# A change to a kernel

A Trainium2 kernel in Tile. Each change is traced through the code before it is run; then its result is given, and at the end why.

## The inputs

From the reference program:

~~~python
kernel_name = 'mk_prb_d1_jaxref_r4_f0e1e1'
~~~

The reference program's inputs, by name, type and shape:

~~~text
L0_attn_query: float32 [2, 2048, 256]
L0_attn_Wq: float32 [256, 256]
L0_attn_bq: float32 [256]
L0_attn_Wk: float32 [256, 256]
L0_attn_bk: float32 [256]
L0_attn_Wv: float32 [256, 256]
L0_attn_bv: float32 [256]
L0_attn_Wo: float32 [256, 256]
L0_attn_bo: float32 [256]
L0_attn_gq: float32 [256]
L0_attn_betaq: float32 [256]
L0_attn_gk: float32 [256]
L0_attn_betak: float32 [256]
L0_attn_gv: float32 [256]
L0_attn_betav: float32 [256]
L0_attn_go: float32 [256]
L0_attn_betao: float32 [256]
L0_attn_scale: float32 []
L0_ffn_router_w: float32 [8, 256]
L0_ffn_up_proj: float32 [8, 256, 512]
L0_ffn_down_proj: float32 [8, 256, 256]
~~~

## The kernel

This version passes the check below. Parts that the changes do not touch are left out, as marked.

~~~python
from contextlib import ExitStack
import numpy as np
import concourse.bass as bass
import concourse.tile as tile
from concourse import mybir
from concourse._compat import with_exitstack
F16 = mybir.dt.float16
F32 = mybir.dt.float32
F8 = mybir.dt.float8e4
F32R = mybir.dt.float32r
I32 = mybir.dt.int32
U8 = mybir.dt.uint8
AF = mybir.ActivationFunctionType
ALU = mybir.AluOpType
AX = mybir.AxisListType
PE = mybir.EngineType.PE
POOL = mybir.EngineType.Pool
SP = mybir.EngineType.SP
B, N, D = 2, 2048, 256
HEADS = 16
DH = D // HEADS
E = 8
P = 128
TB = 512
NT = TB // P
NBLK = N // TB
NM = N // P
KD = D // P
TOK = B * N
TILES = TOK // P
BLOCKS = TOK // TB
EPS = 1e-5
WQ = 3 * D + E
CAP = TOK + P
ROWS = E * CAP + P
ROW = D + 16
AHEAD = 8
SHARE = 1
NOWHERE = float(1 << 20)
FFN_TILES = 2 * TOK // P + E - 1
FIRST = 5
FULL = (2 * FIRST * TB - E * (P - 1) + P - 1) // P
STAGES = ((0, FULL), (FULL, FFN_TILES))
COVERED = FULL + (TOK // P + E - 1) - (TOK - E * (P - 1) + P - 1) // P
LAST_ROOT = FIRST * NT + NT - 1
NEAR = [-15, -8, -4, -2, -1, 0, 1, 2, 4, 8, 15]
def position_bias():
    d = np.abs(np.arange(N)[:, None] - np.arange(N)[None, :]).astype(np.float32)
    bias = np.maximum(np.ceil(np.log2(np.float32(N - 1) / (d + np.float32(1.0)))), 0.0)
    return bias + DH // 2
def shape_constants():
    bias = position_bias()
    tiles = bias.reshape(NM, P, NM, P)
    near = np.zeros((P, len(NEAR), P))
    for n, dist in enumerate(NEAR):
        m = max(0, -dist)
        near[:, n] = tiles[m, :, m + dist, :]
    far = np.zeros((P, 3, NM, N))
    for m in range(NM):
        for q in range(NM):
            if q - m in NEAR:
                continue
            t = tiles[m, :, q, :]
            base = t[P // 2, P // 2]
            d = t - base
            far[0, 0, m, q * P : (q + 1) * P] = base
            far[0, 1, m, q * P : (q + 1) * P] = d[0]
            far[0, 2, m, q * P : (q + 1) * P] = d[-1]
            assert not d[1:-1].any()
    coarse = np.zeros((P, N // 2))
    form = np.zeros((P, P))
    for h in range(2):
        at = h * P // 2
        coarse[at : at + 3 * NM] = far[0].reshape(3 * NM, N)[:, h * N // 2 : (h + 1) * N // 2]
        form[:, at + NM - 1] = 1
        form[0, at + 2 * NM - 1] = 1
        form[-1, at + 3 * NM - 1] = 1
    p = np.arange(P)[:, None]
    heads = p // DH == np.arange(P)[None, :] // DH
    upper = p < np.arange(P)[None, :]
    half = np.zeros((P, P))
    half[:NM] = -0.5
    parts = [
        near.reshape(P, -1),
        coarse,
        form,
        heads,
        np.eye(P),
        upper,
        np.ones((P, P)),
        half,
        np.tile(np.arange(E, 0, -1), (P, NT)),
        np.tile(np.arange(E) * CAP, (P, 1)),
        np.tile(np.arange(FFN_TILES) * P, (P, 1)),
        np.tile(np.arange(FFN_TILES), (P, 1)),
    ]
    out = np.concatenate(parts, axis=1).astype(np.float16)
    assert (out.astype(np.float64) == np.concatenate(parts, axis=1)).all()
    return out, np.cumsum([0] + [a.shape[1] for a in parts])
CONSTS, CUTS = shape_constants()
def shape_numbers():
    p = np.arange(P)[:, None]
    return np.concatenate([np.eye(P), p + P * np.arange(TILES)[None, :]], axis=1).astype(np.float32)
NUMBERS = shape_numbers()
@with_exitstack
def spiking_attention_moe(
# ... lines 107 to 109 left out
    wqkv: bass.AP,
    wo: bass.AP,
    vec: bass.AP,
    scale: bass.AP,
    up: bass.AP,
    down: bass.AP,
    consts: bass.AP,
    numbers: bass.AP,
    out: bass.AP,
):
    nc = tc.nc
    pinned = []
    class InOrder:
        def __init__(self, engine):
            self.engine = engine
        def __getattr__(self, name):
            call = getattr(self.engine, name)
            if not callable(call):
                return call
            return lambda *a, **k: tc.keep_in_program_order(call(*a, **k)) if pinned else call(*a, **k)
    act, dve, pe = (InOrder(e) if n in () else e for n, e in (("act", nc.scalar), ("dve", nc.vector), ("pe", nc.tensor)))
    cp = ctx.enter_context(tc.tile_pool(name="const", bufs=1))
    dr = ctx.enter_context(tc.tile_pool(name="dram", bufs=1, space=bass.MemoryType.DRAM))
    wk = ctx.enter_context(tc.tile_pool(name="work", bufs=2))
    weights_scope, qkv_scope, start_scope, early_scope = (ExitStack() for _ in range(4))
    wp = weights_scope.enter_context(tc.tile_pool(name="weights", bufs=1, side="right"))
    ps = ctx.enter_context(tc.tile_pool(name="ps", bufs=1, space=bass.MemoryType.PSUM))
    xp = qkv_scope.enter_context(tc.tile_pool(name="x", bufs=1, side="right"))
    sp = start_scope.enter_context(tc.tile_pool(name="start", bufs=1))
    BANKS = {"a": 3, "b": 2, "t": 2}
    def psum(name, kind="t", dtype=F32, cols=512):
        return ps.tile([P, cols], dtype, tag=kind, name=name, bufs=BANKS[kind])
    xs = dr.tile([ROWS, ROW], F32, tag="xs", name="xs")
    planes = dr.tile([2 * TOK, D], F32, tag="planes", name="planes")
    levels = dr.tile([3, 4 * D], F32, tag="levels", name="levels")
    def const(shape, dtype, name):
        return cp.tile(shape, dtype, tag=name, name=name)
    def passing(shape, dtype, name, pool=sp):
        return pool.tile(shape, dtype, tag=name, name=name)
    def tokens(t, i):
        return t[i // NBLK, (i % NBLK) * TB : (i % NBLK + 1) * TB, :].rearrange("(t p) d -> p t d", p=P)
    xb = {}
    def load_x(n, queue=nc.sync):
        xb[n] = xp.tile([P, D], F32, tag="x", name=f"x{n}", bufs=AHEAD)
        b, m = divmod(n, NM)
        queue.dma_start(xb[n], x[b, m * P : (m + 1) * P, :])
# ... lines 156 to 161 left out
    num = const([P, NUMBERS.shape[1]], F32, "num")
# ... lines 163 to 169 left out
    con = const([P, CONSTS.shape[1]], F16, "con")
    for lo, hi in ((CUTS[2], CUTS[-1]), (0, CUTS[2])):
        nc.gpsimd.dma_start(con[:, lo:hi], consts[:, lo:hi])
    sign_o = passing([P, D], F32, "sign_o", xp)
    nc.gpsimd.dma_start(sign_o, vec[:, 7 * D : 8 * D].broadcast_to([P, D]))
    scale_sb = const([P, 1], F32, "scale_sb")
    nc.gpsimd.dma_start(scale_sb, scale.broadcast_to([P, 1]))
    def c16(n):
        return con[:, CUTS[n] : CUTS[n + 1]]
    near = c16(0).rearrange("p (n c) -> p n c", c=P)
    coarse = c16(1)
    form = c16(2)
    heads, ident16, upper, ones16 = c16(3), c16(4), c16(5), c16(6)
    half = c16(7)[: 3 * NM, :]
    rank = c16(8).rearrange("p (t e) -> p t e", e=E)
    first_row, steps, tile_no = c16(9), c16(10), c16(11)
    ident, token = num[:, :P], num[:, P:]
    def filled(shape, value, name, dtype=F32):
        t = const(shape, dtype, name)
        dve.memset(t, value)
        return t
    eps = filled([P, 1], EPS, "eps")
    root = const([P, 1], F32, "root")
    act.activation(root, eps, AF.Sqrt)
    minus_half = filled([P, 1], -0.5, "minus_half")
    halves = filled([P, NT], 0.5, "halves")
    ones_f = filled([P, 2 * E], 1.0, "ones_f")
    ones_r = const([P, P], F32R, "ones_r")
    dve.memset(ones_r.bitcast(F32), 1.0)
    bias_r = const([P, 2 * D], F32R, "bias_r")
    def add_bias(dst, norm, start=False, stop=False):
        at = slice(norm // 2 * P // 4, norm // 2 * P // 4 + 2)
        cols = slice(norm % 2 * D, norm % 2 * D + dst.shape[-1])
        pe.matmul(dst, ones_r[at, :], bias_r[at, cols], start=start, stop=stop)
    counts = [filled([P, 1, E], 0.0, f"counts{u}", F16) for u in range(2)]
    masks = [filled([P, NT - 1 + NT, E], 0.0, f"masks{u}", F16) for u in range(2)]
    def split(hi, lo, src, engine=dve):
        act.copy(hi, src)
        engine.tensor_tensor(lo, src, hi.bitcast(F32), ALU.subtract)
    def signs(dst, gain):
        dve.tensor_scalar(dst, gain, 0.0, 2.0, ALU.is_ge, ALU.mult)
        dve.tensor_scalar(dst, dst, -1.0, None, ALU.add)
    signs(sign, sign)
    signs(sign_o, sign_o)
    def centred(raw, cols, sgn, name):
        junk = xp.tile([P, D], F16, tag="junk", name=f"{name}j", bufs=1)
        mean = xp.tile([P, 1], F32, tag="wmean", name=f"{name}m", bufs=4)
        act.activation(junk, raw[:, cols], AF.Copy, scale=1.0 / D, accum_out=mean)
        dve.scalar_tensor_tensor(
            raw[:, cols], raw[:, cols], mean, sgn, ALU.subtract, ALU.mult
        )
    wo_hi, wo_lo = const([P, KD, D], F32R, "wo_hi"), const([P, KD, D], F32R, "wo_lo")
    def output_weights():
        wo_raw = raws.pop("wo")
        for k in range(KD):
            centred(wo_raw[:, k, :], slice(0, D), sign_o, f"wo{k}")
        split(wo_hi, wo_lo, wo_raw)
# ... lines 227 to 249 left out
        for r, src in enumerate((b_hi, b_lo)):
# ... lines 251 to 257 left out
    def deviation(var, n, name, pool):
        s = wk.tile([P, n], F32, tag=f"s{n}", name=f"{name}c", bufs=4)
# ... lines 260 to 263 left out
        s0 = wk.tile([P, n], F32, tag=f"s0{n}", name=f"{name}a", bufs=4)
        r0 = wk.tile([P, n], F32, tag=f"r0{n}", name=f"{name}b", bufs=4)
        act.activation(s0, var, AF.Sqrt, bias=eps)
        def step():
            dve.reciprocal(r0, s0)
            dve.scalar_tensor_tensor(s, var, EPS, r0, ALU.add, ALU.mult)
            dve.tensor_tensor(s, s, s0, ALU.add)
        return s, step
    def fire(dst, y, norm, s):
        dve.scalar_tensor_tensor(
            dst, level[:, norm * D : (norm + 1) * D], s, y, ALU.mult, ALU.is_le, saturate=False
        )
    def mean_square(dst, y, name):
        junk = wk.tile([P, D], F16, tag="sq", name=name, bufs=1)
        act.activation(junk, y, AF.Square, scale=1.0 / 16, accum_out=dst)
    up_hi, up_lo = (passing([P, E, KD, 2 * D], F32R, n, wp) for n in ("up_hi", "up_lo"))
    dn_hi, dn_lo = (passing([P, E, KD, D], F32R, n, wp) for n in ("dn_hi", "dn_lo"))
    raws = {}
    def load_weights(e, part):
        raw = raws[e, part] = qp.tile([P, 2 * D], F32, tag="eraw", name=f"eraw{e}_{part}", bufs=3)
        if part < KD:
            nc.sync.dma_start(raw, up[e, part * P : (part + 1) * P, :])
        else:
            nc.sync.dma_start(raw.rearrange("p (k f) -> p k f", k=KD), down[e].rearrange("(k p) f -> p k f", p=P))
    def expert_weights(e, part):
        raw = raws.pop((e, part))
        if part < KD:
            hi, lo = up_hi[:, e, part, :], up_lo[:, e, part, :]
        else:
            hi, lo = (w[:, e, :, :].rearrange("p k f -> p (k f)") for w in (dn_hi, dn_lo))
        split(hi, lo, raw, nc.gpsimd if (e * (KD + 1) + part) % 3 < SHARE else dve)
    lgap = const([P, TILES], F32, "lgap")
    st = {}
    def rows_of(i):
        st[i]["rows"] = xp.tile([P, NT, ROW], F32, tag="rows", name=f"rows{i}", bufs=3)
        st[i]["lg"] = xp.tile([P, NT, E], F32, tag="lg", name=f"lg{i}", bufs=2)
    def statistics(n):
        i, t = divmod(n, NT)
        if t == 0:
            st[i] = {"mv": xp.tile([P, NT, 2], F32, tag="mvx", name=f"mvx{i}", bufs=2)}
        s6 = xp.tile([P, dve.BN_STATS_DIM], F32, tag="bn", name=f"bn{n}", bufs=4)
        dve.bn_stats(s6, xb[n])
        dve.bn_aggr(st[i]["mv"][:, t, :], s6)
    def norms(i, lo=0, hi=NT):
        mv, c = st[i]["mv"][:, lo:hi, :], hi - lo
        s, step = deviation(mv[:, :, 1], c, f"rx{i}_{lo}", i * NT >= LAST_ROOT)
        step()
        r = xp.tile([P, NT], F32, tag="rx", name=f"rx{i}_{lo}", bufs=2)
        off = xp.tile([P, NT], F32, tag="off", name=f"off{i}_{lo}", bufs=2)
        dve.tensor_scalar(s, s, 0.5, None, ALU.mult)
        dve.reciprocal(r[:, :c], s)
        dve.scalar_tensor_tensor(off[:, :c], mv[:, :, 0], -1.0, r[:, :c], ALU.mult, ALU.mult)
        for t in range(lo, hi):
            xr[i * NT + t] = r[:, t - lo : t - lo + 1], off[:, t - lo : t - lo + 1]
    xr = {}
    def normed(n):
        i, t = divmod(n, NT)
        if t == 0:
            rows_of(i)
        r, off = xr.pop(n)
        act.activation(st[i]["rows"][:, t, :D], xb.pop(n), AF.Identity, scale=r, bias=off)
    def turned(src, pool, bufs, name):
        pt = psum(f"{name}p", cols=D)
        for k in range(KD):
            pe.transpose(pt[:, k * P : (k + 1) * P], src[:, k * P : (k + 1) * P], ident)
        hi = pool.tile([P, D], F32R, tag="hi", name=f"{name}h", bufs=bufs)
        lo = pool.tile([P, D], F32R, tag="lo", name=f"{name}l", bufs=bufs)
        split(hi, lo, pt)
        return hi, lo
    xT = {}
    def transposed(n):
        i, t = divmod(n, NT)
        xT[n] = turned(st[i]["rows"][:, t, :D], wk, 2, f"xT{n}")
    def products(dst, parts, weights, first):
        (a_hi, a_lo), (w_hi, w_lo) = parts, weights
        todo = []
        for k in range(KD):
            c = slice(k * P, (k + 1) * P)
            todo += [(a_hi[:, c], w_hi(k)), (a_hi[:, c], w_lo(k)), (a_lo[:, c], w_hi(k))]
        for n, (a, w) in enumerate(todo):
            pe.matmul(dst, a, w, start=first and n == 0, stop=n == len(todo) - 1)
    yq = {}
    def project(n):
        i, t = divmod(n, NT)
        a_hi, a_lo = xT.pop(n)
        pa, pb = psum(f"ya{n}", "a"), psum(f"yb{n}", "b")
        wide = 2 * D
        seq = []
        for k in range(KD):
            c = slice(k * P, (k + 1) * P)
            seq += [(a_hi[:, c], wq_hi, k), (a_hi[:, c], wq_lo, k), (a_lo[:, c], wq_hi, k)]
        for m, (a, w, k) in enumerate(seq):
            pe.matmul(pa, a, w[:, k, :wide], start=m == 0, stop=False)
        add_bias(pa, 0, stop=True)
        for m, (a, w, k) in enumerate(seq):
            pe.matmul(pb[:, : WQ - wide], a, w[:, k, wide:], start=m == 0, stop=False)
        add_bias(pb[:, :D], 2, stop=True)
        yq[n] = pa, pb
    kv_sum = {}
    spk = {}
    def squares(n):
        i, t = divmod(n, NT)
        pa, pb = yq[n]
        var = wk.tile([P, 3], F32, tag="var", name=f"var{n}", bufs=4)
        for w in range(3):
            src = pa[:, w * D : (w + 1) * D] if w < 2 else pb[:, :D]
            mean_square(var[:, w : w + 1], src, f"sq{n}_{w}")
        dve.tensor_copy(st[i]["lg"][:, t, :], pb[:, D : D + E])
        devs[n] = deviation(var, 3, f"dv{n}", n >= LAST_ROOT)
    devs = {}
    def spikes(n):
        b, m = divmod(n, NM)
        pa, pb = yq.pop(n)
        s, step = devs.pop(n)
        step()
        q = wk.tile([P, D], F16, tag="q", name=f"q{n}", bufs=2)
        k = wk.tile([P, D], F8, tag="k", name=f"k{n}", bufs=2)
        fire(q, pa[:, :D], 0, s[:, 0:1])
        fire(k, pa[:, D : 2 * D], 1, s[:, 1:2])
        fire(v_sb[b][m], pb[:, :D], 2, s[:, 2:3])
        spk[n] = q, k
    def queries_keys(n):
        i, t = divmod(n, NT)
        b, m = divmod(n, NM)
        q, k = spk.pop(n)
        pq = psum(f"pq{n}", dtype=F16, cols=D)
        for ch in range(KD):
            c = slice(ch * P, (ch + 1) * P)
            pe.transpose(pq[:, c], q[:, c], ident16)
        act.activation(
            qT[b][i % NBLK][:, :, t * P : (t + 1) * P], pq.rearrange("p (k c) -> p k c", k=KD),
            AF.Identity, bias=minus_half, saturate=False,
        )
        if m == 0:
            kv_sum[b] = ps.tile([P, D], F32, tag="kv", name=f"kv{b}", bufs=1)
        for ch in range(KD):
            c = slice(ch * P, (ch + 1) * P)
            pe.matmul(kv_sum[b][:, c], k[:, c], v_sb[b][m][:, c], start=m == 0 and ch == 0, stop=False)
    def apart(ins, group="rows", late=False):
        tc.declare_no_dep(ins.ins, group=group, reason="every row has one writer")
        tc.add_to_no_dep_group(group, ins.ins)
        if late:
            tc.add_to_no_dep_group("late", ins.ins)
    def small_tile(shape, name, i, dtype=F32):
        return wk.tile(shape, dtype, tag=name, name=f"{name}{i}")
    def route(i):
        lg, rows = st[i]["lg"], st[i]["rows"]
        def wide(a):
            return a.unsqueeze(2).broadcast_to([P, NT, E])
        mk = small_tile([P, 2, NT, E], "mk", i, F16)
        top = small_tile([P, 2, NT], "top", i)
        at = small_tile([P, 2, NT], "at", i)
        c = small_tile([P, NT, E], "c", i)
        src = lg
        for u in range(2):
            dve.tensor_reduce(top[:, u], src, AX.X, ALU.max)
            dve.tensor_tensor(c, src, wide(top[:, u]), ALU.is_equal)
            dve.tensor_tensor(c, c, rank, ALU.mult)
            dve.tensor_reduce(at[:, u], c, AX.X, ALU.max)
            dve.tensor_tensor(mk[:, u], rank, wide(at[:, u]), ALU.is_equal)
            if u == 0:
                rest = small_tile([P, NT, E], "rest", i)
                dve.scalar_tensor_tensor(rest, mk[:, 0], -3e38, lg, ALU.mult, ALU.add)
                src = rest
        dve.tensor_tensor(lgap[:, i * NT : (i + 1) * NT], top[:, 1], top[:, 0], ALU.subtract)
        s = st[i]
        s["mk"], s["at"], s["c"], s["got"] = mk, at, c, small_tile([P, E], "got", i)
        m = masks[i % 2][:, NT - 1 :, :]
        dve.tensor_tensor(m, mk[:, 0], mk[:, 1], ALU.add)
        dve.tensor_reduce(s["got"], m.rearrange("p t e -> p e t"), AX.X, ALU.add)
        dve.tensor_copy(rows[:, :, D : D + 1], token[:, i * NT : (i + 1) * NT].unsqueeze(2))
        dve.tensor_copy(rows[:, :, D + 1 :], at[:, 0].unsqueeze(2).broadcast_to([P, NT, ROW - D - 1]))
    def ranks(i):
        mx, was = masks[i % 2], counts[i % 2]
        m = mx[:, NT - 1 :, :]
        pr = psum(f"pr{i}", cols=NT * E)
        pr3 = pr.rearrange("p (t e) -> p t e", e=E)
        pe.matmul(pr3, upper, m, start=True, stop=False)
        for back in range(1, NT):
            pe.matmul(pr3, ones16, mx[:, NT - 1 - back : 2 * NT - 1 - back, :], start=False, stop=False)
        pe.matmul(pr3, ones16, was.broadcast_to([P, NT, E]), start=False, stop=True)
        st[i]["pr"] = pr3
    def slots(i):
        s = st.pop(i)
        rows, mk, c = s["rows"], s["mk"], s["c"]
        was, now = counts[i % 2], counts[(i + 1) % 2]
        dve.tensor_tensor(c, s["pr"], first_row.unsqueeze(1).broadcast_to([P, NT, E]), ALU.add)
        dve.tensor_tensor(now[:, 0, :], was[:, 0, :], s["got"], ALU.add)
        w = small_tile([P, 2, NT, E], "w", i)
        dve.tensor_tensor(w, mk, c.unsqueeze(1).broadcast_to([P, 2, NT, E]), ALU.mult)
        slot = wk.tile([P, 2, NT], I32, tag="slot", name=f"slot{i}", bufs=3)
        with nc.allow_low_precision("whole numbers below 2^24"):
            dve.tensor_reduce(slot, w, AX.X, ALU.add)
        for t in range(NT):
            for u in range(2):
                apart(
                    nc.gpsimd.indirect_dma_start(
                        out=xs,
                        out_offset=bass.IndirectOffsetOnAxis(ap=slot[:, u, t : t + 1], axis=0),
                        in_=rows[:, t, :],
                        in_offset=None,
                    ),
                    late=i >= FIRST,
                )
# ... lines 468 to 470 left out
    def tmp(shape, name, i, dtype=F32):
        return wk.tile(shape, dtype, tag=f"m{name}", name=f"m{name}{i}", bufs=1)
    def count(i):
        pc = psum(f"pc{i}", cols=E)
        pe.matmul(pc, ones16, counts[i % 2][:, 0, :], start=True, stop=True)
        return pc
    def full_tiles(dst, n, i):
        more = tmp([P, E, TOK // P], "more", i, F16)
        dve.tensor_tensor(
            more,
            n.unsqueeze(2).broadcast_to([P, E, TOK // P]),
            steps[:, : TOK // P].unsqueeze(1).broadcast_to([P, E, TOK // P]),
            ALU.is_gt,
        )
        dve.tensor_reduce(dst, more, AX.X, ALU.add)
    def cover(pc):
        n = tmp([P, E], "n", "c")
        dve.tensor_copy(n, pc)
        full_tiles(covered, n, "c")
    def pads(pc):
        pad = xp.tile([P, NT, ROW], F32, tag="rows", name="pad", bufs=3)[:, 0, :]
        dve.memset(pad, 0.0)
        dve.memset(pad[:, D : D + 1], NOWHERE)
        apart(nc.gpsimd.dma_start(xs[E * CAP :, :], pad), late=True)
        ends = const([1, E], I32, "ends")
        dve.tensor_tensor(ends, pc[0:1, :], first_row[0:1, :], ALU.add)
        _, at = nc.values_load_multi_w_load_instructions(
            ends[0:1, :], engines=[POOL], min_val=0, max_val=ROWS - 2 * P,
            skip_runtime_bounds_check_because="an expert has at most TOK tokens",
        )
        for e in range(E):
            apart(nc.gpsimd.dma_start(xs[bass.ds(at[e], P), :], pad), late=True)
    def tile_map(stage, pc):
        lo, hi = STAGES[stage]
        tiles, final = hi - lo, stage == len(STAGES) - 1
        n, left = tmp([P, E], "n", stage), tmp([P, 2 * E], "left", stage)
        upto, jump = tmp([P, 2 * E], "upto", stage), tmp([P, 2 * E + 1], "jump", stage)
        one = slice(0, 1)
        a, b = left[:, :E], left[:, E:]
        dve.tensor_scalar(n, pc, 0.0 if final else -float(P - 1), None, ALU.add)
        full_tiles(b, n, stage)
        dve.tensor_tensor(a, b, covered, ALU.min)
        if stage:
            dve.tensor_tensor(b, b, taken, ALU.subtract)
            dve.tensor_tensor(a, a, taken, ALU.subtract)
            dve.tensor_scalar(a, a, 0.0, None, ALU.max)
        dve.tensor_tensor(b, b, a, ALU.subtract)
        dve.tensor_tensor_scan(upto, ones_f, left, 0.0, ALU.mult, ALU.add)
        past = tmp([P, tiles, 2 * E], "past", stage, F16)
        dve.tensor_tensor(
            past,
            tile_no[:, :tiles].unsqueeze(2).broadcast_to([P, tiles, 2 * E]),
            upto.unsqueeze(1).broadcast_to([P, tiles, 2 * E]),
            ALU.is_ge,
        )
        mark, over = const([P, tiles], F32, f"mark{stage}"), tmp([P, tiles], "over", stage)
        dve.tensor_reduce(mark, past, AX.X, ALU.add)
        dve.tensor_scalar(over, mark, float(E), float(E), ALU.is_ge, ALU.mult)
        dve.tensor_scalar(mark, mark, float(2 * E - 1), None, ALU.min)
        dve.tensor_tensor(mark, over, mark, ALU.subtract)
        dve.tensor_scalar(mark, mark, float(E), None, ALU.add)
        row_i, expert_i = const([1, tiles], I32, f"row{stage}"), const([1, tiles], I32, f"expert{stage}")
        dve.tensor_scalar(expert_i, mark[one], -1.0, float(E), ALU.mult, ALU.add)
        ja, jb = jump[one, :E], jump[one, E : 2 * E]
        dve.memset(jump[one, 2 * E :], float(E * CAP))
        if stage:
            dve.scalar_tensor_tensor(ja, taken[one], float(P), first_row[one], ALU.mult, ALU.add)
        else:
            dve.tensor_copy(ja, first_row[one])
        dve.scalar_tensor_tensor(jb, a[one], float(P), ja, ALU.mult, ALU.add)
        start = tmp([1, 1], "start", stage)
        dve.tensor_copy(start, jump[one, 0:1])
        hop = tmp([1, 2 * E], "hop", stage)
        dve.tensor_tensor(hop, jump[one, 1:], jump[one, : 2 * E], ALU.subtract)
        dve.scalar_tensor_tensor(hop, left[one], -float(P), hop, ALU.mult, ALU.add)
        dve.tensor_tensor(past[one], past[one], hop.unsqueeze(1).broadcast_to([1, tiles, 2 * E]), ALU.mult)
        row = tmp([1, tiles], "row", stage)
        dve.tensor_reduce(row, past[one], AX.X, ALU.add)
        dve.scalar_tensor_tensor(row, row, start, steps[one, :tiles], ALU.add, ALU.add)
        dve.tensor_scalar(row_i, row, float(E * CAP), None, ALU.min)
        if not final:
            dve.tensor_scalar(upto, upto, float(tiles), None, ALU.min)
            dve.tensor_tensor(left[:, 1:], upto[:, 1:], upto[:, : 2 * E - 1], ALU.subtract)
            dve.tensor_copy(left[:, :1], upto[:, :1])
            dve.tensor_tensor(taken, a, b, ALU.add)
        for m in range(tiles):
            c = slice(m, m + 1)
            plan[lo + m] = row_i[0:1, c], mark[:, c]
            of_stage[lo + m] = expert_i, m, tiles
    gates = {}
    def gate_values():
        g1, g2 = const([P, TILES], F32, "g1"), const([P, TILES], F32, "g2")
        act.activation(g2, lgap, AF.Exp)
        dve.tensor_scalar(g1, g2, 1.0, None, ALU.add)
        dve.reciprocal(g1, g1)
        dve.tensor_tensor(g2, g2, g1, ALU.mult)
        gates[0], gates[1] = g1, g2
    sums, kv, sT, zb = {}, {}, {}, {}
    def tile_sums(b):
        pr = psum(f"psum{b}", cols=D)
        wide = P // 2 + 3 * NM
        for m in range(NM):
            pe.matmul(pr[:wide, :], form[:, NM - 1 - m : NM - 1 - m + wide], v_sb[b][m], start=m == 0, stop=m == NM - 1)
        sums[b] = wk.tile([wide, D], F16, tag="sums", name=f"sums{b}", bufs=1)
        act.copy(sums[b], pr[:wide, :])
        def keys_values():
            for ch in range(KD):
                c = slice(ch * P, (ch + 1) * P)
                pe.matmul(kv_sum[b][:, c], half, sums[b][: 3 * NM, c], start=False, stop=ch == KD - 1)
            kv[b] = wk.tile([P, KD, P], F16, tag="kvs", name=f"kvs{b}", bufs=1)
            for ch in range(KD):
                dve.scalar_tensor_tensor(
                    kv[b][:, ch, :], kv_sum[b][:, ch * P : (ch + 1) * P], 2.0, heads, ALU.mult, ALU.mult
                )
        return [keys_values]
    def mix(b, j, ch):
        c = slice(ch * P, (ch + 1) * P)
        po = psum(f"po{b}_{j}_{ch}", "a")
        at = j // 2 * P // 2
# ... lines 590 to 614 left out
        def beyond():
            sT[b, j, ch] = wk.tile([P, TB], F32R, tag="sT", name=f"sT{b}_{j}_{ch}", bufs=3)
            dve.tensor_scalar(sT[b, j, ch], po, scale_sb, 0.5, ALU.mult, ALU.is_ge)
        return [beyond]
    def outward(b, j, h):
# ... lines 620 to 630 left out
        def norm():
            var = wk.tile([P, 2], F32, tag="varo", name=f"varo{i}_{h}")
            for u in range(2):
                mean_square(var[:, u : u + 1], pw[:, u * D : (u + 1) * D], f"sqo{i}_{h}{u}")
            later.append(deviation(var, 2, f"dvo{i}_{h}", False))
        def reach():
            s, step = later.pop()
            step()
            if h == 0:
                zb[i] = const([P, NT, D], F8, f"z{i}") if b == 0 else wk.tile([P, NT, D], F8, tag="z", name=f"z{i}")
            for u in range(2):
                fire(zb[i][:, 2 * h + u, :], pw[:, u * D : (u + 1) * D], 3, s[:, u : u + 1])
        return [norm, reach]
    def attention(b):
        units = [lambda: tile_sums(b), lambda: mix(b, 0, 0), lambda: mix(b, 0, 1)]
        for j in range(1, NBLK + 1):
            if j < NBLK:
                units.append(lambda j=j: mix(b, j, 0))
            units += [lambda j=j, h=h: outward(b, j - 1, h) for h in range(2)]
            if j < NBLK:
                units.append(lambda j=j: mix(b, j, 1))
        under_way = []
        def advance():
            for u in list(under_way):
                u.pop(0)()
                if not u:
                    under_way.remove(u)
        while units or under_way:
            advance()
            if units:
                under_way.append(units.pop(0)())
            yield
    f = {}
    regs = {}
    def ffn_load(n):
        xg = fp.tile([P, ROW], F32, tag="xg", name=f"xg{n}", bufs=4)
        row, mark = plan[n]
        r = nc.values_load(
            row, engines=[SP], min_val=0, max_val=E * CAP,
            skip_runtime_bounds_check_because="the row is clamped",
        )
        load = nc.sync.dma_start(xg, xs[bass.ds(r, P), :]).ins
        tc.add_to_no_dep_group("rows", load)
        if n < FULL:
            tc.declare_no_dep(load, group="late", reason="the first stage's rows are full")
        f[n] = {"xg": xg, "mark": mark}
    def ffn_turn(n):
        xg = f[n].pop("xg")
        f[n]["xT"] = turned(xg[:, :D], fp, 3, f"gT{n}")
        to = fp.tile([P, 1], F32, tag="to", name=f"to{n}", bufs=4)
        dest = fp.tile([P, 1], I32, tag="dest", name=f"dest{n}", bufs=6)
        dve.tensor_scalar(to, xg[:, D + 1 : D + 2], f[n].pop("mark"), float(TOK), ALU.not_equal, ALU.mult)
        dve.tensor_tensor(dest, to, xg[:, D : D + 1], ALU.add)
        f[n]["dest"] = dest
    def expert_of(n):
        if n not in regs:
            src, m, tiles = of_stage[n]
            hi = min(m + 8, tiles)
            _, vals = nc.values_load_multi_w_load_instructions(
                src[0:1, m:hi], engines=[PE], min_val=0, max_val=E - 1,
                skip_runtime_bounds_check_because="the expert is clamped",
            )
            regs.update({n + d: v for d, v in enumerate(vals)})
        return regs[n]
    def picked(w, e, k):
        return w[:, bass.ds(e, 1), k, :].rearrange("p a f -> p (a f)")
    def ffn_up(n):
        e = expert_of(n)
        ph = psum(f"ph{n}", "a")
        products(
            ph, f[n].pop("xT"),
            (lambda k: picked(up_hi, e, k), lambda k: picked(up_lo, e, k)), True,
        )
        hid = fp.tile([P, D], F32, tag="hid", name=f"hid{n}", bufs=2)
        act.activation(hid, ph[:, :D], AF.Silu)
        dve.tensor_tensor(hid, hid, ph[:, D:], ALU.mult)
        f[n]["hid"] = hid
    def ffn_turn2(n):
        f[n]["hT"] = turned(f[n].pop("hid"), fp, 3, f"hT{n}")
    def ffn_down(n):
        e = expert_of(n)
        pd = psum(f"pd{n}", "b", cols=D)
        products(
            pd, f[n].pop("hT"),
            (lambda k: picked(dn_hi, e, k), lambda k: picked(dn_lo, e, k)), True,
        )
        y = fp.tile([P, D], F32, tag="y", name=f"y{n}", bufs=4)
        act.copy(y, pd)
        apart(
            nc.gpsimd.indirect_dma_start(
                out=planes,
                out_offset=bass.IndirectOffsetOnAxis(ap=f.pop(n)["dest"][:, 0:1], axis=0),
                in_=y,
                in_offset=None,
                bounds_check=2 * TOK - 1,
                oob_is_err=False,
            ),
            "planes",
        )
    def experts():
        for n in range(3):
            ffn_load(n)
        ffn_turn(0)
        ffn_turn(1)
        ffn_up(0)
        for n in range(FFN_TILES):
            if n + 3 < FFN_TILES:
                ffn_load(n + 3)
            if n + 2 < FFN_TILES:
                ffn_turn(n + 2)
            if n + 1 < FFN_TILES:
                ffn_up(n + 1)
            ffn_turn2(n)
            if n:
                ffn_down(n - 1)
            yield n
        ffn_down(FFN_TILES - 1)
    xz = {}
    def reload_x(i, pool):
        xz[i] = pool.tile([P, NT, D], F32, tag=f"xz{i}", name=f"xz{i}", bufs=1)
        nc.sync.dma_start(xz[i], tokens(x, i))
    for n in range(NT):
        statistics(n)
# ... lines 754 to 760 left out
    for k in range(KD):
        for n in range(3):
            centred(w_raw[:, k, :], slice(n * D, (n + 1) * D), sign[:, n * D : (n + 1) * D], f"w{k}{n}")
        split(wq_hi[:, k, :], wq_lo[:, k, :], w_raw[:, k, :])
    start_scope.close()
    qp = early_scope.enter_context(tc.tile_pool(name="early", bufs=1, reuse_waits="tile"))
    v_sb = [
        [(qp if b == 0 else cp).tile([P, D], F8, tag=f"v{b}_{m}", name=f"v{b}_{m}") for m in range(NM)]
        for b in range(B)
    ]
    qT = [
        [
            (qp if b == 0 else cp).tile([P, KD, TB], F8, tag=f"qT{b}_{j}", name=f"qT{b}_{j}")
            for j in range(NBLK)
        ]
        for b in range(B)
    ]
    weight_parts = [(e, part) for e in range(E) for part in range(KD + 1)]
    early = FIRST * NT + NT
    statistics(NT)
    statistics(NT + 1)
    raws["wo"] = qp.tile([P, KD, D], F32, tag="eraw", name="wo_raw", bufs=3)
    nc.sync.dma_start(raws["wo"], wo.rearrange("(k p) f -> p k f", p=P))
    load_weights(*weight_parts[0])
    pinned.append(True)
    def step(n, fill):
        i, t = divmod(n, NT)
        if n + AHEAD < TILES:
            load_x(n + AHEAD)
        if len(weight_parts) > 1:
            load_weights(*weight_parts[1])
        if n + 1 < TILES:
            transposed(n + 1)
        if n < TILES:
            project(n)
        if t == 1 and 0 < i <= BLOCKS:
            ranks(i - 1)
        next(fill, None)
        if 1 <= n <= TILES:
            squares(n - 1)
        if n + 2 < TILES:
            normed(n + 2)
        if n == 2:
            output_weights()
        if weight_parts:
            expert_weights(*weight_parts.pop(0))
        if n + 6 < TILES:
            statistics(n + 6)
        if 1 <= n <= TILES:
            spikes(n - 1)
        if t == 1 and i + 1 < BLOCKS:
            norms(i + 1)
        if t == 0 and 0 < i <= BLOCKS:
            route(i - 1)
        if t == 1 and 0 < i <= BLOCKS:
            slots(i - 1)
        if 2 <= n <= TILES + 1:
            queries_keys(n - 2)
        next(fill, None)
    idle = iter(())
    att0 = attention(0)
    for n in range(early):
        if n == NBLK * NT + 2:
            pc = count(NBLK)
        if n == NBLK * NT + 3:
            cover(pc)
        step(n, att0 if n > NM else idle)
    for _ in att0:
        pass
    assert not weight_parts
    tile_map(0, count(FIRST))
    early_scope.close()
    fp = ctx.enter_context(tc.tile_pool(name="ffn", bufs=2, reuse_waits="tile"))
    ffn = experts()
    for n in range(early, TILES + 2):
        step(n, idle)
        next(ffn)
    pc = count(BLOCKS)
    pads(pc)
    tile_map(1, pc)
    qkv_scope.close()
    zp = ctx.enter_context(tc.tile_pool(name="again", bufs=1, reuse_waits="tile"))
    gate_values()
    def gather(i, pool):
        pl = pool.tile([P, 2, NT, D], F32, tag="pl", name=f"pl{i}", bufs=2)
        for u in range(2):
            at = u * TOK + i * TB
            tc.add_to_no_dep_group(
                "planes",
                nc.sync.dma_start(pl[:, u], planes[at : at + TB, :].rearrange("(t p) d -> p t d", p=P)).ins,
            )
        return pl
    def add(i, pl, u, t):
        n = i * NT + t
        a = xz[i][:, t, :]
        dve.scalar_tensor_tensor(a, pl[:, u, t, :], gates[u][:, n : n + 1], a, ALU.mult, ALU.add)
    def store(i):
        nc.sync.dma_start(tokens(out, i), xz[i])
    for n in ffn:
        i, at = divmod(n - COVERED - 1, 5)
        if not 0 <= i < NBLK:
            continue
        if at == 0:
            reload_x(i, zp)
            pl = gather(i, zp)
        elif at == 2:
            nc.gpsimd.tensor_tensor(xz[i], xz[i], zb[i], ALU.add)
        elif at > 2:
            u = at - 3
            for t in range(NT):
                add(i, pl, u, t)
            if u:
                store(i)
    pinned.clear()
    weights_scope.close()
    tp = ctx.enter_context(tc.tile_pool(name="tail", bufs=1, side="right", reuse_waits="tile"))
    att1 = attention(1)
    pls = {}
    for i in range(NBLK, BLOCKS):
        reload_x(i, tp)
        pls[i] = gather(i, tp)
    for _ in att1:
        pass
    for i in range(NBLK, BLOCKS):
        for t in range(NT):
            add(i, pls[i], 0, t)
            add(i, pls[i], 1, t)
        nc.gpsimd.tensor_tensor(xz[i], xz[i], zb[i], ALU.add)
        store(i)
_IN_SHAPES = ["x", "wqkv", "wo", "vec", "scale", "up", "down", "consts", "numbers"]
def kernel(**inputs):
    import concourse.bacc as bacc
    from concourse.bass_utils import run_bass_kernel_spmd
    def of(name):
        return np.asarray(inputs["L0_" + name])
    names = ["q", "k", "v", "o"]
    given = {
        "x": of("attn_query"),
        "wqkv": np.concatenate(
            [of(f"attn_W{n}").T for n in names[:3]] + [of("ffn_router_w").T], axis=1
        ),
        "wo": of("attn_Wo").T,
        "vec": np.concatenate(
            [of(f"attn_{kind}{n}") for kind in ("b", "g", "beta") for n in names]
        ).reshape(1, -1),
        "scale": of("attn_scale").reshape(1, 1),
        "up": of("ffn_up_proj"),
        "down": of("ffn_down_proj"),
        "consts": CONSTS,
        "numbers": NUMBERS,
    }
    nc = bacc.Bacc("TRN2", target_bir_lowering=False, num_devices=1)
    arrays, args = {}, []
    for name in _IN_SHAPES:
        a = np.ascontiguousarray(given[name])
        arrays[f"in_{name}"] = a
        args.append(
            nc.dram_tensor(f"in_{name}", a.shape, mybir.dt.from_np(a.dtype), kind="ExternalInput").ap()
        )
    args.append(nc.dram_tensor("out_x", (B, N, D), F32, kind="ExternalOutput").ap())
    with tile.TileContext(nc) as tc:
        spiking_attention_moe(tc, *args)
    r = run_bass_kernel_spmd(nc, [arrays], core_ids=[0])
    return r.results[0]["out_x"]
~~~

## The check

Each version is built for the chip and then run in the instruction-level simulator with its race detector on. The run must end, and the outputs must be finite and agree with the reference within bounds. A version can fail by a data race, a semaphore race, a deadlock, NaN or inf, wrong values, a read of memory that it has not written, or a refusal by the build. The simulator fills memory that was never written with NaN and refuses most reads of bytes that still belong to an earlier tile. Tile gives a tile its slot at its first write; tiles of one tag take their slots in the order in which the code first writes them, while other ready work may be reordered; a deadlock over slots is found when the kernel is built.

## Change 1, to the kernel above

~~~diff
--- before.py
+++ after.py
@@ -34,6 +34,7 @@
 CAP = TOK + P
 ROWS = E * CAP + P
 ROW = D + 16
+TO, GATE, MARK, END = D, D + 2, D + 4, D + 6
 AHEAD = 8
 SHARE = 1
 NOWHERE = float(1 << 20)
@@ -43,6 +44,7 @@
 STAGES = ((0, FULL), (FULL, FFN_TILES))
 COVERED = FULL + (TOK // P + E - 1) - (TOK - E * (P - 1) + P - 1) // P
 LAST_ROOT = FIRST * NT + NT - 1
+AFTER = 20
 NEAR = [-15, -8, -4, -2, -1, 0, 1, 2, 4, 8, 15]
 def position_bias():
     d = np.abs(np.arange(N)[:, None] - np.arange(N)[None, :]).astype(np.float32)
@@ -100,7 +102,8 @@
 CONSTS, CUTS = shape_constants()
 def shape_numbers():
     p = np.arange(P)[:, None]
-    return np.concatenate([np.eye(P), p + P * np.arange(TILES)[None, :]], axis=1).astype(np.float32)
+    to = p[:, :, None] + P * np.arange(TILES)[None, :, None] + TOK * np.array([1, 0])[None, None, :]
+    return np.concatenate([np.eye(P), to.reshape(P, -1)], axis=1).astype(np.float32)
 NUMBERS = shape_numbers()
 @with_exitstack
 def spiking_attention_moe(
@@ -118,16 +121,7 @@
     out: bass.AP,
 ):
     nc = tc.nc
-    pinned = []
-    class InOrder:
-        def __init__(self, engine):
-            self.engine = engine
-        def __getattr__(self, name):
-            call = getattr(self.engine, name)
-            if not callable(call):
-                return call
-            return lambda *a, **k: tc.keep_in_program_order(call(*a, **k)) if pinned else call(*a, **k)
-    act, dve, pe = (InOrder(e) if n in () else e for n, e in (("act", nc.scalar), ("dve", nc.vector), ("pe", nc.tensor)))
+    act, dve, pe = nc.scalar, nc.vector, nc.tensor
     cp = ctx.enter_context(tc.tile_pool(name="const", bufs=1))
     dr = ctx.enter_context(tc.tile_pool(name="dram", bufs=1, space=bass.MemoryType.DRAM))
     wk = ctx.enter_context(tc.tile_pool(name="work", bufs=2))
@@ -183,7 +177,7 @@
     half = c16(7)[: 3 * NM, :]
     rank = c16(8).rearrange("p (t e) -> p t e", e=E)
     first_row, steps, tile_no = c16(9), c16(10), c16(11)
-    ident, token = num[:, :P], num[:, P:]
+    ident, token = num[:, :P], num[:, P:].rearrange("p (n u) -> p n u", u=2)
     def filled(shape, value, name, dtype=F32):
         t = const(shape, dtype, name)
         dve.memset(t, value)
@@ -193,6 +187,7 @@
     act.activation(root, eps, AF.Sqrt)
     minus_half = filled([P, 1], -0.5, "minus_half")
     halves = filled([P, NT], 0.5, "halves")
+    eulers = filled([P, NT], float(np.e), "eulers")
     ones_f = filled([P, 2 * E], 1.0, "ones_f")
     ones_r = const([P, P], F32R, "ones_r")
     dve.memset(ones_r.bitcast(F32), 1.0)
@@ -279,23 +274,28 @@
     up_hi, up_lo = (passing([P, E, KD, 2 * D], F32R, n, wp) for n in ("up_hi", "up_lo"))
     dn_hi, dn_lo = (passing([P, E, KD, D], F32R, n, wp) for n in ("dn_hi", "dn_lo"))
     raws = {}
-    def load_weights(e, part):
-        raw = raws[e, part] = qp.tile([P, 2 * D], F32, tag="eraw", name=f"eraw{e}_{part}", bufs=3)
-        if part < KD:
-            nc.sync.dma_start(raw, up[e, part * P : (part + 1) * P, :])
-        else:
-            nc.sync.dma_start(raw.rearrange("p (k f) -> p k f", k=KD), down[e].rearrange("(k p) f -> p k f", p=P))
-    def expert_weights(e, part):
-        raw = raws.pop((e, part))
-        if part < KD:
-            hi, lo = up_hi[:, e, part, :], up_lo[:, e, part, :]
-        else:
-            hi, lo = (w[:, e, :, :].rearrange("p k f -> p (k f)") for w in (dn_hi, dn_lo))
-        split(hi, lo, raw, nc.gpsimd if (e * (KD + 1) + part) % 3 < SHARE else dve)
-    lgap = const([P, TILES], F32, "lgap")
+    def halved(g, what):
+        of = slice(2 * g, 2 * g + 2)
+        hi, lo, src = (up_hi, up_lo, up) if what == "up" else (dn_hi, dn_lo, down)
+        hi, lo = (w[:, of, :, :].rearrange("p e k f -> p (e k) f") for w in (hi, lo))
+        return hi, lo, src[of].rearrange("e (k p) f -> p (e k) f", p=P)
+    def load_high(g, what):
+        hi, _, src = halved(g, what)
+        nc.gpsimd.dma_start(hi, src)
+    def negate(g, what, part):
+        hi, lo, _ = halved(g, what)
+        n = 1 if what == "up" else 2
+        of = slice(part * n, (part + 1) * n)
+        act.activation(lo[:, of, :], hi[:, of, :].bitcast(F32), AF.Copy, scale=-1.0)
+    def add_all(g, what):
+        _, lo, src = halved(g, what)
+        nc.gpsimd.dma_start(lo, src, accum_op=ALU.add)
     st = {}
+    row_bufs = [passing([P, NT, ROW], F32, f"rows{n}", xp) for n in range(3)]
+    for r in row_bufs:
+        nc.gpsimd.memset(r[:, :, END:], 0.0)
     def rows_of(i):
-        st[i]["rows"] = xp.tile([P, NT, ROW], F32, tag="rows", name=f"rows{i}", bufs=3)
+        st[i]["rows"] = row_bufs[i % 3]
         st[i]["lg"] = xp.tile([P, NT, E], F32, tag="lg", name=f"lg{i}", bufs=2)
     def statistics(n):
         i, t = divmod(n, NT)
@@ -425,14 +425,20 @@
                 rest = small_tile([P, NT, E], "rest", i)
                 dve.scalar_tensor_tensor(rest, mk[:, 0], -3e38, lg, ALU.mult, ALU.add)
                 src = rest
-        dve.tensor_tensor(lgap[:, i * NT : (i + 1) * NT], top[:, 1], top[:, 0], ALU.subtract)
+        gap, share = small_tile([P, NT], "gap", i), small_tile([P, NT], "share", i)
+        dve.tensor_tensor(gap, top[:, 1], top[:, 0], ALU.subtract)
+        nc.gpsimd.tensor_tensor(gap, eulers, gap, ALU.pow)
+        dve.tensor_scalar(share, gap, 1.0, None, ALU.add)
+        dve.reciprocal(share, share)
+        dve.tensor_copy(rows[:, :, GATE + 1], share)
+        dve.tensor_tensor(rows[:, :, GATE], gap, share, ALU.mult)
         s = st[i]
         s["mk"], s["at"], s["c"], s["got"] = mk, at, c, small_tile([P, E], "got", i)
         m = masks[i % 2][:, NT - 1 :, :]
         dve.tensor_tensor(m, mk[:, 0], mk[:, 1], ALU.add)
         dve.tensor_reduce(s["got"], m.rearrange("p t e -> p e t"), AX.X, ALU.add)
-        dve.tensor_copy(rows[:, :, D : D + 1], token[:, i * NT : (i + 1) * NT].unsqueeze(2))
-        dve.tensor_copy(rows[:, :, D + 1 :], at[:, 0].unsqueeze(2).broadcast_to([P, NT, ROW - D - 1]))
+        dve.tensor_copy(rows[:, :, TO : TO + 2], token[:, i * NT : (i + 1) * NT])
+        dve.tensor_copy(rows[:, :, MARK : MARK + 2], at.rearrange("p u t -> p t u"))
     def ranks(i):
         mx, was = masks[i % 2], counts[i % 2]
         m = mx[:, NT - 1 :, :]
@@ -488,9 +494,9 @@
         dve.tensor_copy(n, pc)
         full_tiles(covered, n, "c")
     def pads(pc):
-        pad = xp.tile([P, NT, ROW], F32, tag="rows", name="pad", bufs=3)[:, 0, :]
-        dve.memset(pad, 0.0)
-        dve.memset(pad[:, D : D + 1], NOWHERE)
+        pad = const([P, ROW], F32, "pad")
+        nc.gpsimd.memset(pad, 0.0)
+        nc.gpsimd.memset(pad[:, TO : TO + 2], NOWHERE)
         apart(nc.gpsimd.dma_start(xs[E * CAP :, :], pad), late=True)
         ends = const([1, E], I32, "ends")
         dve.tensor_tensor(ends, pc[0:1, :], first_row[0:1, :], ALU.add)
@@ -557,14 +563,6 @@
             c = slice(m, m + 1)
             plan[lo + m] = row_i[0:1, c], mark[:, c]
             of_stage[lo + m] = expert_i, m, tiles
-    gates = {}
-    def gate_values():
-        g1, g2 = const([P, TILES], F32, "g1"), const([P, TILES], F32, "g2")
-        act.activation(g2, lgap, AF.Exp)
-        dve.tensor_scalar(g1, g2, 1.0, None, ALU.add)
-        dve.reciprocal(g1, g1)
-        dve.tensor_tensor(g2, g2, g1, ALU.mult)
-        gates[0], gates[1] = g1, g2
     sums, kv, sT, zb = {}, {}, {}, {}
     def tile_sums(b):
         pr = psum(f"psum{b}", cols=D)
@@ -677,11 +675,16 @@
     def ffn_turn(n):
         xg = f[n].pop("xg")
         f[n]["xT"] = turned(xg[:, :D], fp, 3, f"gT{n}")
-        to = fp.tile([P, 1], F32, tag="to", name=f"to{n}", bufs=4)
+        both = fp.tile([P, 2, 2], F32, tag="both", name=f"both{n}", bufs=4)
+        of = fp.tile([P, 2], F32, tag="of", name=f"of{n}", bufs=6)
         dest = fp.tile([P, 1], I32, tag="dest", name=f"dest{n}", bufs=6)
-        dve.tensor_scalar(to, xg[:, D + 1 : D + 2], f[n].pop("mark"), float(TOK), ALU.not_equal, ALU.mult)
-        dve.tensor_tensor(dest, to, xg[:, D : D + 1], ALU.add)
-        f[n]["dest"] = dest
+        dve.scalar_tensor_tensor(
+            both, xg[:, MARK : MARK + 2].unsqueeze(1).broadcast_to([P, 2, 2]), f[n].pop("mark"),
+            xg[:, TO : TO + 4].rearrange("p (w u) -> p w u", u=2), ALU.not_equal, ALU.mult,
+        )
+        dve.tensor_reduce(of, both, AX.X, ALU.add)
+        dve.tensor_copy(dest, of[:, 0:1])
+        f[n]["dest"], f[n]["gate"] = dest, of[:, 1:2]
     def expert_of(n):
         if n not in regs:
             src, m, tiles = of_stage[n]
@@ -715,7 +718,7 @@
             (lambda k: picked(dn_hi, e, k), lambda k: picked(dn_lo, e, k)), True,
         )
         y = fp.tile([P, D], F32, tag="y", name=f"y{n}", bufs=4)
-        act.copy(y, pd)
+        act.activation(y, pd, AF.Copy, scale=f[n].pop("gate"))
         apart(
             nc.gpsimd.indirect_dma_start(
                 out=planes,
@@ -775,35 +778,46 @@
         ]
         for b in range(B)
     ]
-    weight_parts = [(e, part) for e in range(E) for part in range(KD + 1)]
-    early = FIRST * NT + NT
     statistics(NT)
     statistics(NT + 1)
-    raws["wo"] = qp.tile([P, KD, D], F32, tag="eraw", name="wo_raw", bufs=3)
+    raws["wo"] = qp.tile([P, KD, D], F32, tag="eraw", name="wo_raw", bufs=1)
     nc.sync.dma_start(raws["wo"], wo.rearrange("(k p) f -> p k f", p=P))
-    load_weights(*weight_parts[0])
-    pinned.append(True)
-    def step(n, fill):
+    def weights():
+        of = [(g, what) for g in range(E // 2) for what in ("up", "down")]
+        ahead, due = 2, []
+        for n, o in enumerate(of):
+            if n == 0:
+                for m in range(ahead):
+                    load_high(*of[m])
+            if n + ahead < len(of):
+                load_high(*of[n + ahead])
+            for part in range(4 if o[1] == "up" else 2):
+                negate(*o, part)
+                yield
+            due.append(o)
+            if len(due) > 1:
+                add_all(*due.pop(0))
+        add_all(*due.pop(0))
+    def step(n, *fills):
         i, t = divmod(n, NT)
+        def fill():
+            for f in fills:
+                next(f, None)
         if n + AHEAD < TILES:
             load_x(n + AHEAD)
-        if len(weight_parts) > 1:
-            load_weights(*weight_parts[1])
         if n + 1 < TILES:
             transposed(n + 1)
         if n < TILES:
             project(n)
         if t == 1 and 0 < i <= BLOCKS:
             ranks(i - 1)
-        next(fill, None)
+        fill()
         if 1 <= n <= TILES:
             squares(n - 1)
         if n + 2 < TILES:
             normed(n + 2)
         if n == 2:
             output_weights()
-        if weight_parts:
-            expert_weights(*weight_parts.pop(0))
         if n + 6 < TILES:
             statistics(n + 6)
         if 1 <= n <= TILES:
@@ -816,76 +830,71 @@
             slots(i - 1)
         if 2 <= n <= TILES + 1:
             queries_keys(n - 2)
-        next(fill, None)
+        fill()
     idle = iter(())
     att0 = attention(0)
+    parts = weights()
+    early = FIRST * NT + NT
     for n in range(early):
         if n == NBLK * NT + 2:
             pc = count(NBLK)
         if n == NBLK * NT + 3:
             cover(pc)
+        if n == FIRST * NT + 2:
+            tile_map(0, count(FIRST))
+        next(parts, None)
         step(n, att0 if n > NM else idle)
     for _ in att0:
         pass
-    assert not weight_parts
-    tile_map(0, count(FIRST))
+    for _ in parts:
+        pass
     early_scope.close()
     fp = ctx.enter_context(tc.tile_pool(name="ffn", bufs=2, reuse_waits="tile"))
     ffn = experts()
     for n in range(early, TILES + 2):
-        step(n, idle)
-        next(ffn)
-    pc = count(BLOCKS)
-    pads(pc)
-    tile_map(1, pc)
+        step(n, ffn)
     qkv_scope.close()
     zp = ctx.enter_context(tc.tile_pool(name="again", bufs=1, reuse_waits="tile"))
-    gate_values()
-    def gather(i, pool):
-        pl = pool.tile([P, 2, NT, D], F32, tag="pl", name=f"pl{i}", bufs=2)
-        for u in range(2):
-            at = u * TOK + i * TB
-            tc.add_to_no_dep_group(
-                "planes",
-                nc.sync.dma_start(pl[:, u], planes[at : at + TB, :].rearrange("(t p) d -> p t d", p=P)).ins,
-            )
-        return pl
-    def add(i, pl, u, t):
-        n = i * NT + t
-        a = xz[i][:, t, :]
-        dve.scalar_tensor_tensor(a, pl[:, u, t, :], gates[u][:, n : n + 1], a, ALU.mult, ALU.add)
+    def gather(i, u):
+        at = u * TOK + i * TB
+        tc.add_to_no_dep_group(
+            "planes",
+            nc.gpsimd.dma_start(
+                xz[i], planes[at : at + TB, :].rearrange("(t p) d -> p t d", p=P), accum_op=ALU.add
+            ).ins,
+        )
     def store(i):
         nc.sync.dma_start(tokens(out, i), xz[i])
+    last = None
     for n in ffn:
+        if n >= AFTER and last is None:
+            pc = count(BLOCKS)
+            last = tile_map(1, pc)
+            pads(pc)
         i, at = divmod(n - COVERED - 1, 5)
         if not 0 <= i < NBLK:
             continue
         if at == 0:
             reload_x(i, zp)
-            pl = gather(i, zp)
-        elif at == 2:
+        elif at < 3:
+            gather(i, at - 1)
+        elif at == 4:
             nc.gpsimd.tensor_tensor(xz[i], xz[i], zb[i], ALU.add)
-        elif at > 2:
-            u = at - 3
-            for t in range(NT):
-                add(i, pl, u, t)
-            if u:
-                store(i)
-    pinned.clear()
+            store(i)
     weights_scope.close()
     tp = ctx.enter_context(tc.tile_pool(name="tail", bufs=1, side="right", reuse_waits="tile"))
     att1 = attention(1)
-    pls = {}
     for i in range(NBLK, BLOCKS):
         reload_x(i, tp)
-        pls[i] = gather(i, tp)
+    for u in range(2):
+        for i in range(NBLK, BLOCKS):
+            gather(i, u)
     for _ in att1:
         pass
     for i in range(NBLK, BLOCKS):
-        for t in range(NT):
-            add(i, pls[i], 0, t)
-            add(i, pls[i], 1, t)
-        nc.gpsimd.tensor_tensor(xz[i], xz[i], zb[i], ALU.add)
+        for h in range(2):
+            t = slice(2 * h, 2 * h + 2)
+            dve.tensor_tensor(xz[i][:, t], xz[i][:, t], zb[i][:, t], ALU.add)
         store(i)
 _IN_SHAPES = ["x", "wqkv", "wo", "vec", "scale", "up", "down", "consts", "numbers"]
 def kernel(**inputs):
~~~

### Trace

1. The hunks, in order.
 - Constants: `TO, GATE, MARK, END = 256, 258, 260, 262` of a 272-wide row, and `AFTER = 20`.
 - `shape_numbers` gives two destinations per token, and `token` becomes `[P, n, 2]`.
 - `InOrder` and `pinned` go. `eulers` is added.
 - Expert weights: `load_weights`/`expert_weights` become `load_high`, `negate` and `add_all`, on the gpsimd DMA queue and act.
 - `rows` become three fixed buffers with a memset tail.
 - `route` writes the gates into the rows. `pads` uses a `const` tile `pad`.
 - `gate_values` goes. `ffn_turn` computes `both`, `of` and `dest`; `ffn_down` scales by the gate.
 - The stage-0 map moves to n == 22, and `step` takes `ffn` as its fill. The stage-1 map and the pads move into the `for n in ffn` loop behind `last`.
 - `gather` becomes an accumulating DMA into `xz`; the tail adds change.

2. Numbers: FULL = (5120-1016+127)//128 = 33, FFN_TILES = 64+7 = 71, COVERED = 33+39-25 = 47, early = 24.

3. Destinations. `to` is token+TOK in column 0 and token in column 1. `both` is (row mark != tile mark) * value, over two columns. If the tile's expert is the row's first choice, column 0 is zeroed and `of[:,0]` is token; if it is the second, token+TOK. The old form was token + TOK*(first != mark), the same. The gate comes out as `share` for the first choice and `gap*share` for the second. Pad rows have mark 0 and every tile mark is at least 1, so both terms stay: 2^21, beyond `bounds_check`, and gate 0. All these are finite.

4. Who writes the row bytes? Columns 0–255 come from `normed`, 256–261 from `route`, 262–271 from the memset. The buffer for block i is i % 3, with tracked reuse. Every column is written before the scatter. `eulers ** gap` has gap ≤ 0, so it is finite, and gpsimd touches only SBUF there.

5. Weights. `load_high` writes a float32r tile from float32. The Trainium skill's DMA page ties casts and accumulation to the GpSimd queue, and these DMAs are issued there. `negate` writes lo = -hi over four slices for "up" (n=1) and two for "down" (n=2), covering all four (e k) slices. `add_all` then adds the source, giving src-hi, after the tracked write of lo. `(e k)` merges, since the e stride is KD k-strides. The generator yields 4*(4+2) = 24 times; the trailing `for _ in parts` runs the last `add_all` calls. No fault shows.

6. Stage-0 map. At n == 22, `count(5)` reads `counts[1]`; `slots(4)` wrote it in step 21 (i=5, t=1). `cover` ran at n = 19, so `covered` is filled. The data is the same as before.

7. Steps 24..33 call `fill()` twice, so `ffn` yields 0..19. `ffn_load(n+3)` has reached 22, inside stage 0's 0..32. The next yield, in the final loop, is n = 20, and `slots(7)` ran in step 33. `count(8)` reads `counts[0]`, which is right. Stage 1's first load, tile 33, comes in the generator's trip n = 30.

8. The guard: `if n >= AFTER and last is None:` with `last = tile_map(1, pc)`. Does `tile_map` return anything? Its body ends with `plan[lo + m] = ...` and `of_stage[lo + m] = expert_i, m, tiles`; the hunk there only removes `gate_values`. There is no return, so `last` stays None. The block therefore runs for n = 20, 21, ..., 70: 51 counts, 51 stage-1 maps and 51 rounds of `pads`.

9. Do the repeated maps change values? `taken` is updated only `if not final`, and `counts` no longer changes, so each round gives the same plan. Values repeat.

10. Do the repeats deadlock over slots? `mark1` is `const`, one slot. Tile 33 is loaded in generator trip 30 with the mark of round 29. Round 30 then wants that slot, and `ffn_turn(33)` in trip 31 still has to read the old one. The write of mark 30 waits for that later-coded read. `ffn_turn(33)` needs load 33 (row of round 29), its `t` PSUM slot behind pc 30, and `both`/`of`/`dest`. pc 30 is released by `n` and `ends`, which do not need mark 30. So the read can go first. Load 34 needs the row of round 30, hence mark 30, hence `ffn_turn(33)`, which does not need load 34. The chain advances, with no cycle in the printed lines.

11. What orders the repeated pad writes among themselves? `pad` is one slot: the next round's memset waits for the earlier round's DMAs, which read it. So write against write in `xs` is ordered by that slot.

12. What orders a later pad write against an earlier load? The load is put in "rows" by `tc.add_to_no_dep_group("rows", load)`. Each pad DMA goes through `apart`, whose `declare_no_dep(... group="rows", reason="every row has one writer")` drops its dependencies on that whole group, loads included. In the passing code `pads` ran once, before every load of stage 1, and those loads waited for it. Now round n writes after load n+3 has been coded.

13. By hand at the end: load 70 is coded in trip 67, then rounds 67..70 write `xs[E*CAP:, :]` again and the P rows after each expert's end. A spare tile is clamped to row E*CAP, and an expert's last partial tile reads pad rows behind its end, so the two touch the same DRAM bytes. The E*CAP write needs only gpsimd's memset of `pad`, which waits on older pad DMAs and not on the SP load. The load waits for pads coded earlier, not for later ones.

14. Could another chain order them by accident? `ends` sits after the map on dve, and mark's write waits for an `ffn_turn`. That would hold the eight end writes of its round, and only if the scheduler keeps `ends` behind the blocked mark; the same round's E*CAP write has no such path. The two DMAs are on different queues, and the DMA page says nothing orders them except a wait on the completion semaphore. The bytes are equal, so values survive; the access pair remains unordered.

15. The rest. `gather` adds into `xz[i]` after `reload_x`, with tracked writes to one tile, u = 0 then u = 1, as the page's warning on accumulating DMAs needs. It begins at n = 49 for block 0, after `ffn_down(48)` is coded, past COVERED. The tail adds halves of `xz` and `zb` on dve and stores after both.

16. `deviation`, `levels_biases`, `mix` and `outward` are partly left out; the diff changes none of them.

17. Forecast: the map and the pads are repeated because `last` never leaves None. The pads' rewrite of `xs`, which dropped its ordering against the stage-1 loads, is the first fault expected, seen by the race detector. A slot deadlock in the repeats is the next possibility, and a pass would need every such pair to be ordered by chance.

Verdict before the run: it fails with a data race (chance of passing: 21 in 100).

### Result

The version failed with a data race.

~~~text
RaceCondition: Single-core race (core 0)
WRITE(xs_75) without proper synchronization with prior op READ(xs_75) that updates DMAHW5_49 to 176, but this WRITE only waited on DMAHW5_49 >= 160. Both are SDMA packets (numbered per (queue, engine) ring, over the whole run, in the order their producers registered them): prior is packets on HWDGE queue of SP (qSPDynamicHW) engines 0,1,2,3,4,5,6,7,8,9,10,11,12,13,14,15 (#83 on engine 0); current is packets on SWDGE queue 0 (qPoolDynamic) engines 0,1,2,3,4,5,6,7,8,9,10,11,12,13,14,15 (#269 on engine 0): different DMA queues, and nothing but a waited semaphore orders packets across queues. Reme [cut]
Prior Instruction I-6095 :  SP DMACopy wait:S[PE_49]>=1495 out=[dt.float32@xg39_6091_set:[[272, 128], [1, 272]], R64[SP_bcreg0_lo:SP_bcreg0_hi]] in=[dt.float32@xs_75_set:R[SP_tmp_15970][[272, 128], [1, 272]], R64[SP_bcreg0_lo:SP_bcreg0_hi]] queue=qSPDynamicHW mode=Copy oob_is_err=True cce_op=AluOpType.bypass single_packet=False ant_dge_precooked=True  update:S[DMAHW5_49]+=16
Current Instruction I-6202 :  PL DMACopy out=[dt.float32@xs_75_set:R[Pool_tmp_15974][[272, 128], [1, 272]], R64[Pool_bcreg1_lo:Pool_bcreg1_hi]] in=[dt.float32@pad_6179_set:[[272, 128], [1, 272]], R64[Pool_bcreg1_lo:Pool_bcreg1_hi]] queue=qPoolDynamic mode=Copy oob_is_err=True cce_op=AluOpType.bypass single_packet=False ant_dge_precooked=False  update:S[DMASW5_49]+=16
~~~

## Trying a fix

Steps 8 and 12 found this. xg39 is load I-6095, coded in trip 36; I-6202 is a later-coded pad write at a Pool register address, so one of the eight end writes. Its DMAHW5_49 >= 160 misses the load's 176. The guard needs a value other than None.

~~~diff
--- before.py
+++ after.py
@@ -870,5 +870,6 @@
         if n >= AFTER and last is None:
             pc = count(BLOCKS)
-            last = tile_map(1, pc)
+            last = pc
+            tile_map(1, pc)
             pads(pc)
         i, at = divmod(n - COVERED - 1, 5)
~~~

The count, the stage-1 map and the pads now run once, at n = 20. Load 33 is coded in trip 30, so every stage-1 load follows the nine pad writes and keeps its wait on them. Stage-0 loads read full tiles, whose rows the pads never touch. No tile or byte is added. The accumulating gathers and the final adds come later in the run and may still hide a fault. Chance of passing: 86 in 100.

The patched version passed the check.

The run confirms that one round of count, map and pads ends the race, and that no second fault lay behind it in the simulator; the patched version was not run on a chip. The patch cures the fault: `last` now holds `pc`, so the guard closes after n = 20. No part of the change is given up, and no wait is added by hand. A `return` of some value at the end of `tile_map` would be another place.

## Why change 1 failed

The rule is in `apart` and `ffn_load`: a write that declares no dependency on group "rows" does not wait for a load in that group, even one coded before it. A stage-1 load (`n >= FULL`) does wait for the pads coded before it, so the order holds in one direction. Before the change, `pads(pc)` stood once ahead of the loop that codes those loads, and that placement protected the rows.

On a chip each round writes the same constants to rows that hold no token, so values would likely be unchanged (not run).

The trace in hindsight. The forecast was right, and by the real cause. Steps 8 and 12 decided it, and both hold. Step 13 worked its example on the `E*CAP` write and the last loads, while the message names an end write and an earlier load. Step 14's open doubt is settled for that write: the chain through `mark` did not order it. Step 10's slot deadlock, listed in step 17 as the next possibility, did not occur, since the program was built and ran; the patched version maps stage 1 once, so it lacks that risk.

To carry over. Where a once-only guard tests a value that a function returns, check that the function returns something; then, if the repeated block contains DMAs declared free of dependencies on a group, look for reads of the same rows coded before the later rounds.
